# A change to a kernel

A Trainium2 kernel in raw Bass. Each change is traced through the code before it is run; then its result is given, and at the end why.

## The inputs

From the reference program:

~~~python
kernel_name = 'mk_conv_attn_hybrid_d4_conv_nchw1024_r4_a5df83'
~~~

The reference program's inputs, by name, type and shape:

~~~text
x: float32 [4, 256, 16, 16]
L0_conv_w1: float32 [64, 256, 1, 1]
L0_conv_gn1_scale: float32 [64]
L0_conv_gn1_bias: float32 [64]
L0_conv_w_off: float32 [27, 64, 3, 3]
L0_conv_b_off: float32 [27]
L0_conv_w2: float32 [64, 64, 3, 3]
L0_conv_gn2_scale: float32 [64]
L0_conv_gn2_bias: float32 [64]
L0_conv_w3: float32 [256, 64, 1, 1]
L0_conv_gn3_scale: float32 [256]
L0_conv_gn3_bias: float32 [256]
L1_conv_in_proj_w: float32 [768, 256]
L1_conv_in_proj_b: float32 [768]
L1_conv_dw_w: float32 [256, 1, 3]
L1_conv_dw_b: float32 [256]
L1_conv_dbc_w: float32 [34, 256]
L1_conv_dbc_b: float32 [34]
L1_conv_A_log: float32 [2, 8]
L1_conv_Dparam: float32 [2]
L1_conv_mobius: float32 [2, 4]
L1_conv_out_proj_w: float32 [256, 256]
L1_conv_out_proj_b: float32 [256]
L2_attn_w_qkv: float32 [256, 768]
L2_attn_w_proj: float32 [256, 256]
L2_attn_b_proj: float32 [256]
L2_ffn_gate_w: float32 [8, 256]
L2_ffn_w1: float32 [8, 512, 256]
L2_ffn_w2: float32 [8, 256, 512]
L2_ffn_w3: float32 [8, 512, 256]
L3_attn_Wq: float32 [256, 256]
L3_attn_Wk: float32 [256, 256]
L3_attn_Wv: float32 [256, 256]
L3_attn_Wo: float32 [256, 256]
L3_attn_bo: float32 [256]
L3_ffn_Wg: float32 [256, 8]
L3_ffn_W1: float32 [8, 256, 1024]
L3_ffn_W2: float32 [8, 256, 1024]
L3_ffn_W3: float32 [8, 1024, 256]
~~~

## The kernel

This version passes the check below. Parts that the changes do not touch are left out, as marked.

~~~python
from contextlib import ExitStack
import numpy as np
import concourse.bass as bass
from concourse import mybir
F32 = mybir.dt.float32
BF16 = mybir.dt.bfloat16
I32 = mybir.dt.int32
U32 = mybir.dt.uint32
ACT = mybir.ActivationFunctionType
ALU = mybir.AluOpType
AX_X = mybir.AxisListType.X
P = 128
B, C, HW = 4, 256, 16
N = HW * HW
TOK = B * N
CT = C // P
NT = N // P
TT = TOK // P
CB = 64
TAPS = 9
S = 8
HEADS = 2
AH, HD = 16, 16
E = 8
QUARTER = P // 4
MAXBLK = ((2 * TOK + E * (QUARTER - 1)) // QUARTER + 3) // 4
BANK = 512
class GroupNorm:
    def __init__(self, name, sb, sem, parts, cols, eps):
# ... lines 30 to 34 left out
        self.var = sb(f"{name}_var", [parts, cols])
        self.sd = sb(f"{name}_sd", [parts, cols])
# ... lines 37 to 39 left out
        self.s_moments = sem(f"{name}_moments")
        self.s_grouped = sem(f"{name}_grouped")
        self.s_var = sem(f"{name}_var")
        self.s_sd = sem(f"{name}_sd")
# ... lines 44 to 46 left out
    def partition_moments(self, dve):
# ... lines 48 to 50 left out
        last.then_inc(self.s_moments, 1)
        dve.wait_ge(self.s_moments, 1)
        dve.tensor_tensor(self.square[:], self.moments[:, :, 0], self.moments[:, :, 0],
                          ALU.mult).then_inc(self.s_moments, 1)
        dve.wait_ge(self.s_moments, 2)
        dve.tensor_tensor(self.moments[:, :, 1], self.moments[:, :, 1], self.square[:],
                          ALU.add).then_inc(self.s_moments, 1)
    def group_mean(self, pe, psum, averaging):
        pe.wait_ge(self.s_moments, 3)
        pe.matmul(psum, averaging, self.moments[:].rearrange("p c k -> p (c k)"),
                  start=True, stop=True).then_inc(self.s_grouped, 1)
    def variance(self, dve, psum):
# ... lines 63 to 68 left out
        dve.scalar_tensor_tensor(self.var[:], self.group[:, :, 1], self.eps, self.square[:],
                                 ALU.add, ALU.subtract).then_inc(self.s_var, 1)
    def deviation(self, act):
        act.wait_ge(self.s_var, 3)
        act.activation(self.sd[:], self.var[:], ACT.Sqrt).then_inc(self.s_sd, 1)
    def affine(self, dve, gamma=None, beta=None):
        dve.wait_ge(self.s_sd, 1)
        dve.reciprocal(self.scale[:], self.sd[:]).then_inc(self.s_affine, 1)
# ... lines 77 to 89 left out
class PixelOrder:
    def __init__(self, sb, sem, k, room):
# ... lines 92 to 107 left out
        self.before = take(NT, N)
# ... lines 109 to 119 left out
        self.steps = 0
    def load(self, sp, k):
        for dst, name in ((self.mobius[:], "mobius"), (self.z, "z"), (self.before, "before"), (self.iota, "iota_n")):
            sp.dma_start(dst, k.dram[name]).then_inc(self.s_in, 16)
    def root(self, act):
# ... lines 125 to 127 left out
        act.activation(self.det[:, 1, :], self.det[:, 0, :], ACT.Sqrt).then_inc(self.s_det, 1)
    def step(self, dve, ins):
        self.steps += 1
        ins.then_inc(self.s_mob, 1)
        dve.wait_ge(self.s_mob, self.steps)
    def coefficients(self, dve):
# ... lines 134 to 141 left out
        self.step(dve, dve.reciprocal(det[:, 2, :], det[:, 1, :]))
        self.step(dve, dve.tensor_tensor(mob[:], mobius[:], det[:, 2, :].unsqueeze(2).broadcast_to([P, HEADS, 4]), ALU.mult))
# ... lines 144 to 155 left out
    def quotient(self, dve, h):
# ... lines 157 to 164 left out
        self.step(dve, dve.reciprocal(DI, DR))
        self.step(dve, dve.tensor_tensor(self.value[:, h, :], RE, DI, ALU.mult))
    def rank(self, dve):
        for h in range(HEADS):
            for t in range(NT):
                own, i = self.value[:, h, N + t:N + t + 1], NT * h + t
                dve.tensor_scalar(self.less[:, i, :], self.value[:, h, 0:N], own, None, ALU.is_lt).then_inc(self.s_rank, 1)
# ... lines 172 to 177 left out
        dve.tensor_reduce(self.rank_of[:].rearrange("p h t -> p (h t)"), self.less, AX_X, ALU.add).then_inc(self.s_rank, 1)
# ... lines 179 to 184 left out
def deformable_conv(nc, sem, sbuf, psum, k):
    with ExitStack() as ctx:
        def sb(name, shape, dt=F32):
            return ctx.enter_context(nc.sbuf_tensor(name, shape, dt))
# ... lines 189 to 197 left out
        pair = sb("pair", [P, P])
# ... lines 199 to 217 left out
        s_w = sem("l0_weights_loaded")
# ... lines 219 to 250 left out
        def _(sp):
            sp.dma_start(w1[:], k.dram["w1"]).then_inc(s_w1, 16)
            sp.dma_start(x[:], k.dram["x"]).then_inc(s_x, 16)
            order.load(sp, k)
            for dst, src in ((pair, k.dram["pair"]), (gn64, k.dram["gn64"]), (w_off, k.dram["w_off"]), (b_off, k.dram["b_off"]),
                             (grid, k.dram["grid"]), (iota, k.dram["iota"]), (w2, k.dram["w2"]), (k.ident_sb, k.dram["ident"]),
                             (k.avg8_sb, k.dram["avg8"]), (w3, k.dram["w3"]), (gn256, k.dram["gn256"])):
                sp.dma_start(dst[:], src).then_inc(s_w, 16)
        LOADED = 16 * 11
        @block.gpsimd
        def _(pool):
            pool.memset(image[:], 0.0).then_inc(s_pad, 1)
            for b in range(B):
# ... lines 264 to 267 left out
                pool.tensor_tensor(weights[:, b % 2, 1, :, :].rearrange("p k (y x) -> p k y x", y=HW),
                                   hat[:, T, TAPS:, :].unsqueeze(3).broadcast_to([P, TAPS, HW, HW]),
                                   hat[:, T, :TAPS, :].unsqueeze(2).broadcast_to([P, TAPS, HW, HW]),
                                   ALU.mult).then_inc(s_wp, 1)
        @block.vector
        def _(dve):
# ... lines 274 to 279 left out
            dve.wait_ge(s_w, LOADED)
# ... lines 281 to 289 left out
            dve.tensor_tensor(om[:], psum[:, 5, 0:TT * 3 * TAPS].rearrange("p (t o) -> p t o", t=TT),
                              b_off[:].unsqueeze(1).broadcast_to([P, TT, 3 * TAPS]), ALU.add).then_inc(s_oms, 1)
# ... lines 292 to 294 left out
            for b in range(B):
                shape = [P, NT * 2 * TAPS, HW]
                tiles = slice(NT * b, NT * b + NT)
                dve.tensor_tensor(hat[:, tiles].rearrange("p t k i -> p (t k) i"),
                                  pos[:, tiles].rearrange("p t k -> p (t k)").unsqueeze(2).broadcast_to(shape),
                                  iota[:].unsqueeze(1).broadcast_to(shape), ALU.subtract).then_inc(s_dist, 1)
            def mask_hats(b):
                tiles = slice(NT * b, NT * b + NT)
                dve.wait_ge(s_tent, b + 1)
                dve.tensor_tensor(hat[:, tiles, TAPS:, :], hat[:, tiles, TAPS:, :],
                                  mask[:, tiles].unsqueeze(3).broadcast_to([P, NT, TAPS, HW]), ALU.mult).then_inc(s_hat, 1)
            def sampling(b):
# ... lines 307 to 310 left out
                dve.tensor_tensor(weights[:, b % 2, 0, :, :].rearrange("p k (y x) -> p k y x", y=HW),
                                  hat[:, T, TAPS:, :].unsqueeze(3).broadcast_to([P, TAPS, HW, HW]),
                                  hat[:, T, :TAPS, :].unsqueeze(2).broadcast_to([P, TAPS, HW, HW]),
# ... lines 314 to 365 left out
        def _(act):
            order.root(act)
            g1.deviation(act)
# ... lines 369 to 400 left out
            g2.deviation(act)
# ... lines 402 to 405 left out
            g3.deviation(act)
# ... lines 407 to 411 left out
            g4.deviation(act)
# ... lines 413 to 418 left out
        def _(pe):
# ... lines 420 to 427 left out
            pe.wait_ge(s_w, LOADED)
            g1.group_mean(pe, psum[:, 4, 0:2 * B], pair[:])
# ... lines 430 to 460 left out
            for b in range(B):
                for j in range(BANKS):
# ... lines 463 to 470 left out
                    for a in range(GROUP):
                        s, tap = (GROUP * j + a) // TAPS, (GROUP * j + a) % TAPS
                        for t in range(NT):
                            last = pe.transpose(psum[:, J % 4, a * N + P * t:a * N + P * t + P],
                                                weights[:, b % 2, t, tap, P * s:P * s + P], k.ident_sb[:])
# ... lines 476 to 479 left out
            g2.group_mean(pe, psum[:, 4, 0:B], pair[:])
# ... lines 481 to 489 left out
def selective_scan(nc, sem, sbuf, psum, k):
# ... lines 491 to 493 left out
    with ExitStack() as ctx:
        def sb(name, shape, dt=F32):
            return ctx.enter_context(nc.sbuf_tensor(name, shape, dt))
# ... lines 497 to 507 left out
        res, gate, x_perm, y_scan = (k.ring_late[:, i * CT * TOK:(i + 1) * CT * TOK].rearrange("p (t n) -> p t n", t=CT)
# ... lines 509 to 529 left out
        s_w = sem("l1_weights_loaded")
# ... lines 531 to 577 left out
        def _(sp):
            for dst, src in ((w_in, k.dram["w_in"]), (b_in, k.dram["b_in"]), (dw, k.dram["dw"])):
                sp.dma_start(dst[:], src).then_inc(s_w_in, 16)
            for dst, src in ((w_dbc, k.dram["w_dbc"]), (b_dbc, k.dram["b_dbc"]), (a_log, k.dram["a_log"]), (d_skip, k.dram["d_skip"]),
                             (w_out, k.dram["w_out"]), (b_out, k.dram["b_out"]), (select, k.dram["select"])):
                sp.dma_start(dst[:], src).then_inc(s_w, 16)
            for n in range(SCAN_CHUNKS):
                load_chunk(sp, k, k.dram["f2_experts"], n, 0, k.s_ring2)
# ... lines 586 to 606 left out
        def _(dve):
# ... lines 608 to 623 left out
            dve.wait_ge(s_w, LOADED)
            dve.tensor_tensor(dbc[:].rearrange("p t h j -> p t (h j)"), psum[:, 6, 0:TT * W].rearrange("p (t w) -> p t w", w=W),
                              b_dbc[:].unsqueeze(1).broadcast_to([P, TT, W]), ALU.add).then_inc(s_so, 1)
# ... lines 627 to 636 left out
            dve.reciprocal(soft[:, TMP], soft[:, AB]).then_inc(s_so, 1)
# ... lines 638 to 646 left out
            dt_wide = soft[:, DT].unsqueeze(3).broadcast_to([P, TT, HEADS, S])
            dve.tensor_tensor(rows[:, :, :, 0, 0:S], dt_wide,
                              a_neg[:].rearrange("p (h s) -> p h s", h=HEADS).unsqueeze(1).broadcast_to([P, TT, HEADS, S]),
# ... lines 650 to 687 left out
            for half in range(2):
                for h in range(HEADS):
# ... lines 690 to 695 left out
                    dve.tensor_tensor(y[:, h, cols], y[:, h, cols], gate[:, h, cols], ALU.mult).then_inc(s_y, 1)
                    dve.wait_ge(s_y, 3 * i + 2)
                    dve.tensor_tensor(y[:, h, cols], y[:, h, cols], res[:, h, cols], ALU.add).then_inc(s_y, 1)
            def add_bias(i):
# ... lines 700 to 702 left out
                dve.tensor_tensor(silu_out[:, i % DEEP, :].rearrange("p (a c) -> p a c", a=2),
                                  psum[:, i, :].rearrange("p (a c) -> p a c", a=2),
                                  b_out[:].unsqueeze(1).broadcast_to([P, 2, C]), ALU.add).then_inc(s_ob, 1)
# ... lines 706 to 715 left out
        def scanned(act, pair):
            h, half = pair // 2, pair % 2
            act.wait_ge(s_acc, S * (pair + 1))
            act.activation(y_scan[:, h, BANK * half:BANK * half + BANK], psum[:, 6 + pair % 2, :],
                           ACT.Copy).then_inc(s_ys, 1)
        @block.scalar
        def _(act):
            act.wait_ge(s_w_in, 16 * 3)
            act.activation(warm[:], b_in[:], ACT.Silu)
            def silu_in(i):
# ... lines 726 to 731 left out
                else:
                    target = (res if i < 2 * CT else gate)[:, i % CT, :]
# ... lines 734 to 739 left out
            act.wait_ge(s_w, LOADED)
# ... lines 741 to 766 left out
            for i in range(STEPS):
# ... lines 768 to 771 left out
                if i in (4, 5):
                    act.activation(gate[:, i - 4, :], gate[:, i - 4, :], ACT.Silu).then_inc(s_gate, 1)
# ... lines 774 to 783 left out
        def _(pe):
            for h in range(HEADS):
                for r in range(NT):
                    for t in range(NT):
                        last = pe.transpose(psum[:, 4 + h, N * r + P * t:N * r + P * t + P],
                                            order[:, h, t, P * r:P * r + P], k.ident_sb[:])
# ... lines 790 to 803 left out
            pe.wait_ge(s_w, LOADED)
# ... lines 805 to 811 left out
            for i in range(TT // 2):
                for a in range(2):
                    for t in range(CT):
                        last = pe.transpose(psum[:, i, C * a + P * t:C * a + P * t + P],
                                            xf[:, t, P * (2 * i + a):P * (2 * i + a) + P], k.ident_sb[:])
# ... lines 817 to 842 left out
            def sum_states(i):
                pair, s = i // S, i % S
                pe.wait_ge(s_cm, i + 1)
                if pair >= 2 and s == 0:
                    pe.wait_ge(s_ys, pair - 1)
                pe.matmul(psum[:, 6 + pair % 2, :], k.ident_sb[:], prod[:, i % DEEP, :],
                          start=(s == 0), stop=(s == S - 1)).then_inc(s_acc, 1)
            def spread(i, row, bank, done):
# ... lines 851 to 853 left out
            spread(0, 1, 2, s_bdt)
            spread(1, 1, 2, s_bdt)
            spread(0, 0, 0, s_bda)
            for i in range(STEPS):
                if i + 2 < STEPS:
                    pe.wait_ge(s_dtb, i + 1)
                    spread(i + 2, 1, 2, s_bdt)
                if i + 1 < STEPS:
                    if i >= 1:
                        pe.wait_ge(s_scan, i)
                    spread(i + 1, 0, 0, s_bda)
                if i >= 2:
                    pe.wait_ge(s_cm, i - 1)
                spread(i, 2, 4, s_bc)
# ... lines 868 to 872 left out
            for i in range(TT // 2):
                for a in range(2):
                    for t in range(CT):
                        last = pe.transpose(psum[:, i, C * a + P * t:C * a + P * t + P],
                                            k.x1[:, t].rearrange("p b n -> p (b n)")[:, P * (2 * i + a):P * (2 * i + a) + P],
                                            k.ident_sb[:])
                last.then_inc(s_x1t, 1)
            pe.wait_ge(s_ys, PAIRS)
            for i in range(TT // 2):
                pe.wait_ge(s_x1o, i + 1)
                for a in range(2):
                    for h in range(HEADS):
                        last = pe.transpose(psum[:, i, C * a + P * h:C * a + P * h + P],
                                            y_scan[:, h, P * (2 * i + a):P * (2 * i + a) + P], k.ident_sb[:])
# ... lines 887 to 904 left out
class LayerNorm:
    def __init__(self, name, sb, sem, eps):
# ... lines 907 to 909 left out
        self.var = sb(f"{name}_var", [P, TT])
        self.sd = sb(f"{name}_sd", [P, TT])
        self.rstd = sb(f"{name}_rstd", [P, TT])
        self.s_raw = sem(f"{name}_raw")
        self.s_moments = sem(f"{name}_moments")
        self.s_sd = sem(f"{name}_sd")
        self.s_rstd = sem(f"{name}_rstd")
        self.s_out = sem(f"{name}_out")
    def statistics(self, dve, t, i):
# ... lines 919 to 921 left out
            dve.wait_ge(self.s_raw, T + 1)
            last = dve.bn_aggr(self.moments[:, T, :], self.raw[:, T, :])
        last.then_inc(self.s_moments, 1)
# ... lines 925 to 934 stand in the diff
        dve.wait_ge(self.s_rstd, i + 1)
        for T in (2 * i, 2 * i + 1):
            dve.tensor_scalar(out[:, T, :], t[:, T, :], self.moments[:, T, 0:1], self.rstd[:, T:T + 1],
# ... lines 938 to 944 left out
def square_identity(pe, k, bank, times):
    for _ in range(times):
        pe.matmul(bank[:, 0:P], k.ident_sb[:], k.ident_sb[:], start=True, stop=True)
# ... lines 948 to 971 left out
def attention(nc, sem, sbuf, psum, k, w, causal, tag, prefetch):
    with ExitStack() as ctx:
        def sb(name, shape, dt=F32):
            return ctx.enter_context(nc.sbuf_tensor(f"{tag}_{name}", shape, dt))
        def sm(name):
            return sem(f"{tag}_{name}")
# ... lines 978 to 992 left out
        expo_low = k.ring_last[:, 2 * CHUNK_COLS - 2 * TOK:].rearrange("p (u j n) -> p u j n", u=2, j=2)
# ... lines 994 to 998 left out
        ln = LayerNorm(f"{tag}_ln", sb, sem, 1e-5)
        s_w = sm("weights_loaded")
# ... lines 1001 to 1044 left out
        def _(sp):
            for dst, src in ((wqkv, w["wqkv"]), (w_proj, w["w_proj"]), (b_proj, w["b_proj"])):
                sp.dma_start(dst[:], src).then_inc(s_w, 16)
            if causal:
                sp.dma_start(later[:], k.dram["later"]).then_inc(s_w, 16)
            sp.dma_start(stack_k[STACK:].rearrange("r s h n -> r (s h n)"), k.dram["ones16"]).then_inc(s_ones_rows, 16)
# ... lines 1051 to 1072 left out
        def _(pool):
            pool.memset(values[:, :, :, HD:], 1.0).then_inc(s_ones, 1)
            pool.wait_ge(s_ones, 1)
            pool.wait_ge(s_w, 16 * WEIGHTS)
            pool.wait_ge(ln.s_out, TT)
            pool.tensor_tensor(k.t[:], k.t[:], b_proj[:].unsqueeze(1).broadcast_to([P, TT, C]), ALU.add).then_inc(s_bias, 1)
# ... lines 1079 to 1099 left out
        def _(dve):
            ln.image_by_image(dve, k.t, normed)
# ... lines 1102 to 1110 left out
            def take_max(i):
# ... lines 1112 to 1121 left out
                dve.tensor_reduce(maxima[:, g, :, h], psum[:, i % 2, :].rearrange("p (t m) -> p t m", t=NT),
                                  AX_X, ALU.max).then_inc(s_mx, 1)
# ... lines 1124 to 1127 left out
            def divide(g):
                turned = psum[:, 6 + g % 2, :].rearrange("p (a h d) -> p a h d", a=NT, h=GROUP)
                dve.wait_ge(s_ct, g + 1)
                dve.reciprocal(inverse[:, g % 2], turned[:, :, :, HD]).then_inc(s_inv, 1)
                dve.wait_ge(s_inv, g + 1)
                dve.tensor_tensor(ctx_t[:, g % 2].rearrange("p a (h d) -> p a h d", d=HD), turned[:, :, :, 0:HD],
                                  inverse[:, g % 2].unsqueeze(3).broadcast_to([P, NT, GROUP, HD]), ALU.mult).then_inc(s_div, 1)
# ... lines 1135 to 1140 left out
            if causal:
                dve.wait_ge(s_w, 16 * WEIGHTS)
# ... lines 1143 to 1150 left out
            for g in range(GROUPS):
                for unit in range(UNITS):
# ... lines 1153 to 1159 left out
                    for ahead in maxima_ahead(i):
                        take_max(ahead)
            add_residual(GROUPS - 2)
            divide(GROUPS - 1)
# ... lines 1164 to 1170 stand in the diff
                               ACT.Copy).then_inc(s_hto, 1)
            def split(i):
                act.wait_ge(s_qk, i + 1)
                act.activation(part_of(i, 0), psum[:, split_bank(i), :], ACT.Copy).then_inc(s_hi, 1)
# ... lines 1175 to 1222 left out
        def _(pe):
            def turn_image(i):
                pe.wait_ge(ln.s_out, 2 * i + 2)
                for t in range(CT):
                    for a in range(2):
                        last = pe.transpose(psum[:, 4 + i, N * t + P * a:N * t + P * a + P],
                                            normed[:, 2 * i + a, P * t:P * t + P], k.ident_sb[:])
                last.then_inc(s_ht, 1)
# ... lines 1231 to 1245 left out
            square_identity(pe, k, psum[:, 0, :], 9)
            turn_image(0)
            square_identity(pe, k, psum[:, 0, :], 3)
            turn_image(1)
            square_identity(pe, k, psum[:, 0, :], 5)
            pe.wait_ge(s_w, 16 * WEIGHTS)
# ... lines 1252 to 1254 left out
            turn_image(2)
            turn_image(3)
# ... lines 1257 to 1283 left out
            def turn_maxima(g, taken):
# ... lines 1285 to 1287 left out
                for t in range(NT):
                    last = pe.transpose(psum[0:GROUP, 0, P * t:P * t + P], maxima[:, g, t, :], k.ident_sb[:])
# ... lines 1290 to 1325 left out
            def turn_contexts(g):
                pe.wait_ge(s_raw, g + 1)
                for a in range(NT):
                    for j in range(NT):
                        last = pe.transpose(psum[:, 6 + g % 2, N * a + P * j:N * a + P * j + P],
                                            raw[:, g % 2, N * j + P * a:N * j + P * a + P], k.ident_sb[:])
                last.then_inc(s_ct, 1)
            def turn_back(g):
                pe.wait_ge(s_div, g + 1)
                for a in range(NT):
                    last = pe.transpose(psum[:, 6 + g % 2, P * a:P * a + P], ctx_t[:, g % 2, a, :], k.ident_sb[:])
# ... lines 1337 to 1357 left out
            for g in range(GROUPS):
                for unit in range(UNITS):
# ... lines 1360 to 1371 left out
                    for ahead in maxima_ahead(i):
                        scores_for_max(ahead)
# ... lines 1374 to 1377 left out
CHUNK = 512
CHUNK_COLS = 2 * CT * CHUNK + CHUNK // P * C
# ... lines 1380 to 1383 left out
def load_chunk(sp, k, weights, e, part, loaded):
    place, column = CHUNK_COLS * e, CHUNK_COLS * part
    sp.dma_start(k.ring[:, place:place + CHUNK_COLS], weights[e, :, column:column + CHUNK_COLS]).then_inc(loaded[part], 16)
def experts_ffn(nc, sem, sbuf, psum, k, w, passes, s_loaded, tag, finish=None):
    STEPS = passes * MAXBLK
    assert RING_CHUNKS == E and MAXBLK % 2 == 0
    with ExitStack() as ctx:
        def sb(name, shape, dt=F32):
            return ctx.enter_context(nc.sbuf_tensor(f"{tag}_{name}", shape, dt))
        def sm(name):
# ... lines 1394 to 1400 stand in the diff
        normed = k.h[:].rearrange("p t b n -> p (t b n)").rearrange("p (t c) -> p t c", c=C)
        top = sb("top", [P, TT, E])
        top_at = sb("top_at", [P, TT, E], U32)
# ... lines 1404 to 1406 left out
        share = sb("share", [P, 4, TT])
        count = sb("count", [P, E])
        blocks = sb("blocks", [P, E])
        block_end = sb("block_end", [P, E])
# ... lines 1411 to 1414 left out
        edges = sb("edges", [P, MAXBLK])
        iota_p = sb("iota_p", [P, P])
        labels = sb("labels", [P, 2 * TT + 1])
# ... lines 1418 to 1420 left out
        label_hot = sb("label_hot", [P, 2, 2, TT, MAXBLK], BF16)
        unused = sb("unused", [P, MAXBLK])
        number = sb("number", [P, MAXBLK])
# ... lines 1424 to 1430 stand in the diff
                (3, 0): k.x1[:].rearrange("p t b n -> p (t b n)"), (3, 1): k.h[:].rearrange("p t b n -> p (t b n)")}
        w_down = sb("w_down", [P, 3, 2, CHUNK // P * C])
# ... lines 1433 to 1439 stand in the diff
        xs = sb("xs", [P, 2, C])
        x_t = sb("x_t", [P, 2, CT, P])
        silu = sb("silu", [P, 2, CHUNK])
# ... lines 1443 to 1447 left out
        ln = LayerNorm(f"{tag}_ln", sb, sem, 1e-5)
        s_w = sm("weights_loaded")
# ... lines 1450 to 1454 left out
        s_exp = sm("router_exp")
# ... lines 1456 to 1459 left out
        s_hot = sm("one_hot_rows")
        s_tile = sm("tile_labels_by_block")
        s_own = sm("row_labels_by_block")
# ... lines 1463 to 1468 stand in the diff
        s_xt = sm("x_transposed")
        s_xto = sm("x_t_out")
        s_uv = sm("up_weights_of_tiles_1_and_2_copied")
# ... lines 1472 to 1484 left out
        s_t = sm("tokens_updated")
        s_ft = sm("final_transposed")
        s_fo = sm("final_out")
# ... lines 1488 to 1493 stand in the diff
                table[0:1, 0, step % MAXBLK, tiles], [engine], min_val=0, max_val=(E - 1) * CHUNK_COLS)
            return columns
        def wait_loaded(eng, step):
# ... lines 1497 to 1506 stand in the diff
            for e in range(ATTENTION_CHUNKS, E):
                load_chunk(sp, k, w["experts"], e, 0, s_loaded)
            sp.wait_ge(ln.s_out, TT)
# ... lines 1510 to 1516 stand in the diff
                        sp.wait_ge(s_loaded[1], 16 * e)
                    if e < E - 1:
                        done = sp.value_load(free_at[0:1, e:e + 1], min_val=1, max_val=4 * MAXBLK)
                        sp.wait_ge(s_dn, done)
                    else:
                        sp.wait_ge(s_dn, 4 * MAXBLK)
# ... lines 1523 to 1528 left out
            if finish is not None:
                for i in range(TT // 2):
                    sp.wait_ge(s_fo, i + 1)
                    sp.dma_start(finish[i], k.x1[:, :, i, :]).then_inc(s_st, 16)
# ... lines 1533 to 1539 stand in the diff
            pool.wait_ge(s_slot, 1)
            pool.wait_ge(s_nd, 32)
            def load_x(step):
                j, b = step % MAXBLK, step % 2
# ... lines 1544 to 1547 left out
            def store_y(step):
                j, b = step % MAXBLK, step % 2
                pool.wait_ge(s_y, step + 1)
                if step < STEPS - MAXBLK:
                    pool.dma_start(k.earlier_y[P * j:P * j + P], y[:, b, :]).then_inc(s_yd[b], 16)
                else:
                    pool.indirect_dma_start(out=k.rows_out, out_offset=bass.IndirectOffsetOnAxis(ap=to_row[:, j:j + 1], axis=0),
                                            in_=y[:, b, :], in_offset=None).then_inc(s_yd[b], 16)
            def load_earlier_y(step):
                j, b = step - MAXBLK, step % 2
# ... lines 1558 to 1562 left out
            for step in range(STEPS):
                if step + 2 < STEPS:
                    load_x(step + 2)
                if step == 2:
                    pool.wait_ge(s_to, 1)
                if step >= 2:
                    store_y(step - 2)
                if step >= MAXBLK:
# ... lines 1571 to 1574 left out
        def _(dve):
            ln.image_by_image(dve, k.t, normed)
            n = 0
            def step(ins):
                nonlocal n
                n += 1
                ins.then_inc(s_r, 1)
                dve.wait_ge(s_r, n)
# ... lines 1583 to 1594 left out
            dve.wait_ge(s_r, n)
            step(dve.tensor_copy(choice[:], top_at[:, :, 0:2]))
            every, both = [P, TT, E], [P, 2, TT, E]
            step(dve.tensor_tensor(chosen[:], iota_e[:].unsqueeze(1).unsqueeze(1).broadcast_to(both),
# ... lines 1599 to 1611 stand in the diff
                                          psum[:, 5, 0:TT * E].rearrange("p (t e) -> p t e", t=TT), ALU.mult, ALU.add))
            step(dve.tensor_tensor(taken, place.unsqueeze(1).broadcast_to(both), chosen[:], ALU.mult))
            step(dve.tensor_reduce(slot[:].rearrange("p c t -> p (c t)"), taken.rearrange("p c t e -> p (c t) e"),
                                   AX_X, ALU.add))
# ... lines 1616 to 1618 left out
            many = [P, 2 * TT, MAXBLK]
            dve.tensor_tensor(in_block.rearrange("p c t b -> p (c t) b"),
                              block_of[:].rearrange("p c t -> p (c t)").unsqueeze(2).broadcast_to(many),
                              edges[:].unsqueeze(1).broadcast_to(many), ALU.is_equal).then_inc(s_blk, 1)
            for c in range(2):
                for part in range(2):
# ... lines 1625 to 1647 stand in the diff
                dve.wait_ge(s_si, q + 1)
                dve.tensor_tensor(gated[:, b, :], silu[:, b, :], psum[:, 2 * b + 1, :], ALU.mult).then_inc(s_g, 1)
            def take_x(q):
                dve.wait_ge(s_xt, q + 1)
                dve.tensor_copy(x_t[:, q % 2].rearrange("p t n -> p (t n)"), psum[:, X_BANK, 0:C]).then_inc(s_xto, 1)
            def copy_up(q, at, tile):
                if tile == 1:
                    wait_loaded(dve, q)
                dve.tensor_copy(w_up[tile, q % 2], k.ring[:, bass.ds(at[tile - 1], 2 * CT * CHUNK)]).then_inc(s_uv, 1)
# ... lines 1657 to 1663 stand in the diff
                dve.wait_ge(s_dn, 4 * (q + 1))
                if q >= 2:
                    dve.wait_ge(s_yd[b], 16 * (q // 2))
                if q < MAXBLK:
                    dve.tensor_copy(y[:, b, :], psum[:, Y_BANK, 0:C]).then_inc(s_y, 1)
# ... lines 1669 to 1682 stand in the diff
                    take_x(q + 1)
                    copy_up(q + 1, ahead, 2)
                copy_down(q, at)
                gate(q)
                at = ahead
                if q + 2 < STEPS:
                    ahead = ring_columns(mybir.EngineType.DVE, q + 2, pair)
# ... lines 1690 to 1692 left out
            for i in range(TT // 2):
                dve.wait_ge(s_got[i], 16)
                for c in range(2):
                    for a in range(2):
                        T = 2 * i + a
                        if c:
                            dve.wait_ge(s_t, 4 * i + a + 1)
                        dve.scalar_tensor_tensor(k.t[:, T, :], got[:, T, c, :], share[:, 2 + c, T:T + 1], k.t[:, T, :],
# ... lines 1701 to 1715 stand in the diff
            def silu_of(q):
                b = q % 2
                act.wait_ge(s_up, 2 * q + 1)
                act.activation(silu[:, b, :], psum[:, 2 * b, :], ACT.Silu).then_inc(s_si, 1)
# ... lines 1720 to 1723 left out
            def copy_up(q, at):
                wait_loaded(act, q)
                act.activation(w_up[3, q % 2], k.ring[:, bass.ds(at[1], 2 * CT * CHUNK)], ACT.Copy).then_inc(s_ua, 1)
# ... lines 1727 to 1737 stand in the diff
            at = ring_columns(mybir.EngineType.Activation, 0, pair)
            copy_up(0, at)
            for q in range(STEPS):
                if q + 1 < STEPS:
                    ahead = ring_columns(mybir.EngineType.Activation, q + 1, pair)
                if q:
                    take_gated(q - 1)
                if q + 1 < STEPS:
                    copy_up(q + 1, ahead)
                silu_of(q)
                copy_down(q, at)
                at = ahead
# ... lines 1750 to 1755 left out
        def _(pe):
            def turn_image(i):
                pe.wait_ge(ln.s_out, 2 * i + 2)
                for t in range(CT):
                    for a in range(2):
                        last = pe.transpose(psum[:, i, N * t + P * a:N * t + P * a + P],
                                            normed[:, 2 * i + a, P * t:P * t + P], k.ident_sb[:])
                last.then_inc(s_ht, 1)
            def gate_logits(i):
                pe.wait_ge(s_hto, i + 1)
                for a in range(2):
                    T = 2 * i + a
                    for t in range(CT):
                        last = pe.matmul(psum[:, LOGITS_BANK + i, E * a:E * a + E], h_t[:, t, P * T:P * T + P], gate_w[:, t, :],
                                         start=(t == 0), stop=(t == CT - 1))
                last.then_inc(s_lg, 1)
            square_identity(pe, k, psum[:, 3, :], 9)
# ... lines 1773 to 1783 stand in the diff
            for T in range(TT):
                last = pe.matmul(psum[:, 6, 0:E], earlier[:, 1, :], either[:, T, :], start=(T == 0), stop=(T == TT - 1))
            last.then_inc(s_count, 1)
            ranks = psum[:, 5, 0:TT * E]
            pe.matmul(ranks, earlier[:, 0, :], either[:].rearrange("p t e -> p (t e)"), start=True, stop=False)
            for T in range(TT - 1):
# ... lines 1790 to 1795 stand in the diff
                for T in range(TT):
                    if T % (TT // 2) == 0:
                        pe.wait_ge(s_hot, 2 * c + T // (TT // 2) + 1)
                    for value in range(2):
# ... lines 1800 to 1806 stand in the diff
                if q:
                    pe.wait_ge(s_xto, q)
                for t in range(CT):
                    last = pe.transpose(psum[:, X_BANK, P * t:P * t + P], xs[:, b, P * t:P * t + P], k.ident_sb[:])
# ... lines 1811 to 1828 left out
            def turn_gated(q):
                b = q % 2
                pe.wait_ge(s_g, q + 1)
                for a in range(CHUNK // P):
                    last = pe.transpose(psum[:, G_BANK + b, P * a:P * a + P], gated[:, b, P * a:P * a + P], k.ident_sb[:])
                last.then_inc(s_gt, 1)
            def down(q, at):
# ... lines 1836 to 1847 left out
                        last = pe.matmul(psum[rows, Y_BANK, 0:C], gated_t[:, b, P * a + QUARTER * tile:P * a + QUARTER * tile + QUARTER],
                                         w_down[:, tile - 1, b, C * a:C * a + C], start=first, stop=final,
                                         tile_position=(0, QUARTER * tile))
# ... lines 1851 to 1859 stand in the diff
            for q in range(1, STEPS):
                ahead = ring_column(q)
                turn_gated(q - 1)
                if q + 1 < STEPS:
                    turn_x(q + 1)
                up(q, ahead)
                down(q - 1, at)
                at = ahead
            turn_gated(STEPS - 1)
            down(STEPS - 1, at)
            if finish is not None:
                for i in range(TT // 2):
                    pe.wait_ge(s_t, 4 * (i + 1))
                    for t in range(CT):
                        for a in range(2):
                            last = pe.transpose(psum[:, i, N * t + P * a:N * t + P * a + P],
                                                k.t[:, 2 * i + a, P * t:P * t + P], k.ident_sb[:])
# ... lines 1877 to 1879 left out
def _host_arrays(inputs):
# ... lines 1881 to 1886 left out
        return np.repeat(v[..., None], B, axis=-1)
# ... lines 1888 to 1899 left out
    a["ident"] = np.eye(P, dtype=np.float32)
    a["pair"] = np.kron(np.eye(P // 2), np.full((2, 2), 0.5)).astype(np.float32)
    a["avg8"] = np.kron(np.eye(P // 8), np.full((8, 8), 0.125)).astype(np.float32)
    n = np.arange(N).reshape(NT, P)
    taps = np.arange(TAPS)
# ... lines 1905 to 1907 left out
    a["grid"] = np.tile(grid, (1, B, 1)).astype(np.float32)
    a["iota"] = np.tile(np.arange(HW, dtype=np.float32), (P, 1))
# ... lines 1910 to 1918 left out
    side = np.linspace(-1.0, 1.0, HW, dtype=np.float32)
# ... lines 1920 to 1922 left out
    a["before"] = (np.arange(N) < n.T[:, :, None]).astype(np.float32)
    a["iota_n"] = np.tile(np.arange(N, dtype=np.float32), (P, 1))
    order = np.arange(P)
    forbid = np.float32(-1e30)
    above = np.where(order[None, :] > order[:, None], forbid, 0.0)
    a["later"] = np.concatenate([np.zeros((P, P)), above], 1).astype(np.float32)
# ... lines 1929 to 1941 left out
        chunks = first.shape[2] // CHUNK
        return np.concatenate([cols(m, c, part) for c in range(chunks) for part, m in enumerate((first, second, last))], -1)
    a["f2_gate"] = tiles(f["L2_ffn_gate_w"].T)
    a["f2_experts"] = experts(*(f["L2_ffn_" + n].transpose(0, 2, 1) for n in ("w1", "w3", "w2")))
# ... lines 1946 to 1952 stand in the diff
    a["labels"] = np.concatenate([np.tile(P * tile_and_choice.reshape(1, -1), (P, 1)), np.arange(P)[:, None]], 1).astype(np.float32)
    a["own_slot"] = (2 * TOK + P + np.arange(MAXBLK * P).reshape(MAXBLK, P).T).astype(np.float32)
    a["steps"] = np.tile(np.concatenate([[-1.0], np.arange(QUARTER, TOK, QUARTER)]).astype(np.float32), (P, 1))
    a["earlier"] = np.stack([order[:, None] < order[None, :], np.ones((P, P))], 1).astype(bf16)
    a["ones16"] = np.ones((MAXROWS, SLOTS_G * GROUP * N)).astype(bf16)
    rows = np.arange(96)[:, None]
    a["select"] = np.repeat((rows % 32 == np.arange(3 * S))[:, :, None], P, 2).astype(bf16)
    return {n: np.ascontiguousarray(m) for n, m in a.items()}
def build(nc, k, out):
    with ExitStack() as ctx:
        def sem(name):
            return ctx.enter_context(nc.semaphore(name))
        def sb(name, shape, dt=F32):
            return ctx.enter_context(nc.sbuf_tensor(name, shape, dt))
        psum = ctx.enter_context(nc.psum_tensor("psum", [P, 8, BANK], F32))
        k.ident_sb = sb("ident_sb", [P, P])
# ... lines 1969 to 1973 left out
        k.ring = sb("ring", [P, RING_CHUNKS * CHUNK_COLS])
        k.ring_late = k.ring[:, SCAN_CHUNKS * CHUNK_COLS:]
        k.ring_last = k.ring[:, ATTENTION_CHUNKS * CHUNK_COLS:]
        k.rows_in = nc.dram_tensor("rows_in", (2 * TOK, C), F32, kind="Internal").ap()
        k.earlier_y = nc.dram_tensor("earlier_y", (MAXBLK * P, C), F32, kind="Internal").ap()
        k.rows_out = nc.dram_tensor("rows_out", (2 * TOK + MAXBLK * P, C), F32, kind="Internal").ap()
        k.s_ring2 = [sem("layer_2_experts_loaded")]
        k.s_ring3 = [sem("layer_3_first_chunks_loaded"), sem("layer_3_second_chunks_loaded")]
        a2 = dict(wqkv=k.dram["a2_wqkv"], w_proj=k.dram["a2_w_proj"], b_proj=k.dram["a2_b_proj"])
        a3 = dict(wqkv=k.dram["a3_wqkv"], w_proj=k.dram["a3_w_proj"], b_proj=k.dram["a3_b_proj"])
        f2 = dict(gate=k.dram["f2_gate"], experts=k.dram["f2_experts"])
        f3 = dict(gate=k.dram["f3_gate"], experts=k.dram["f3_experts"])
# ... lines 1986 to 1988 left out
        def prefetcher(name, wanted, loaded):
            def prefetch(sp, i):
                if i < len(wanted):
                    load_chunk(sp, k, k.dram[name], wanted[i], 0, loaded)
# ... lines 1993 to 2010 left out
def _declare(nc, arrays):
    k = Shared()
    k.dram = {n[3:]: nc.dram_tensor(n, m.shape, mybir.dt.from_np(m.dtype), kind="ExternalInput").ap()
# ... lines 2014 to 2025 left out
~~~

## The check

Each version is built for the chip and then run in the instruction-level simulator with its race detector on. The run must end, and the outputs must be finite and agree with the reference within bounds. A version can fail by a data race, a semaphore race, a deadlock, NaN or inf, wrong values, a read of memory that it has not written, or a refusal by the build. The simulator fills memory that was never written with NaN and refuses most reads of bytes that still belong to an earlier tile.

## Change 1, to the kernel above

~~~diff
--- before.py
+++ after.py
@@ -925,10 +925,9 @@
         dve.wait_ge(self.s_moments, 2 * i + 1)
         dve.tensor_scalar(self.var[:, 2 * i:2 * i + 2], self.moments[:, 2 * i:2 * i + 2, 1], self.eps, None,
                           ALU.add).then_inc(self.s_moments, 1)
-    def deviation(self, act):
-        for i in range(TT // 2):
-            act.wait_ge(self.s_moments, 2 * i + 2)
-            act.activation(self.sd[:, 2 * i:2 * i + 2], self.var[:, 2 * i:2 * i + 2], ACT.Sqrt).then_inc(self.s_sd, 1)
+    def deviation(self, act, i):
+        act.wait_ge(self.s_moments, 2 * i + 2)
+        act.activation(self.sd[:, 2 * i:2 * i + 2], self.var[:, 2 * i:2 * i + 2], ACT.Sqrt).then_inc(self.s_sd, 1)
     def normalise(self, dve, t, out, i):
         dve.wait_ge(self.s_sd, i + 1)
         dve.reciprocal(self.rstd[:, 2 * i:2 * i + 2], self.sd[:, 2 * i:2 * i + 2]).then_inc(self.s_rstd, 1)
@@ -1164,7 +1163,8 @@
             add_residual(GROUPS - 1)
         @block.scalar
         def _(act):
-            ln.deviation(act)
+            for i in range(TT // 2):
+                ln.deviation(act, i)
             def take_turned(i):
                 act.wait_ge(s_ht, i + 1)
                 act.activation(h_t[:, :, N * i:N * i + N], psum[:, 4 + i, :].rearrange("p (t n) -> p t n", t=CT),
@@ -1394,7 +1394,6 @@
             return sem(f"{tag}_{name}")
         gate_w = sb("gate_w", [P, CT, E])
         iota_e = sb("iota_e", [P, E])
-        iota_b = sb("iota_b", [P, 4 * MAXBLK])
         steps = sb("steps", [P, QUARTERS])
         earlier = sb("earlier", [P, 2, P], BF16)
         h_t = k.x1[:].rearrange("p t b n -> p t (b n)")
@@ -1424,7 +1423,8 @@
         own_slot = sb("own_slot", [P, MAXBLK])
         from_row = sb("from_row", [P, MAXBLK], U32)
         to_row = sb("to_row", [P, MAXBLK], U32)
-        expert = sb("expert", [P, 4 * MAXBLK])
+        past = sb("past", [P, E - 1])
+        expert = sb("expert", [P, 1])
         table = sb("table", [P, 2, MAXBLK, 4], I32)
         own_up = sb("w_up", [P, 4, 2 * CT * CHUNK])
         w_up = {(1, 0): own_up[:, 0], (1, 1): own_up[:, 1], (2, 0): own_up[:, 2], (2, 1): own_up[:, 3],
@@ -1433,7 +1433,6 @@
         scratch = w_down[:, 0].rearrange("p b n -> p (b n)")
         over = scratch[:, 0:E * QUARTERS].rearrange("p (e n) -> p e n", e=E)
         in_block = scratch[:, 256:256 + 2 * TT * MAXBLK].rearrange("p (c t b) -> p c t b", c=2, t=TT)
-        past = scratch[:, 640:640 + 4 * MAXBLK * E].rearrange("p (j e) -> p j e", e=E)
         taken = scratch[:, 1216:1216 + 2 * TT * E].rearrange("p (c t e) -> p c t e", c=2, t=TT)
         place = scratch[:, 1344:1344 + TT * E].rearrange("p (t e) -> p t e", t=TT)
         free_at = sb("free_at", [P, E], I32)
@@ -1463,6 +1462,8 @@
         s_turn = sm("slots_turned_around")
         s_slot = sm("rows_to_gather_ready")
         s_to = sm("rows_to_store_ready")
+        s_expert = sm("expert_of_quarter_ready")
+        s_spread = sm("experts_of_quarters_spread")
         s_table = sm("table_ready")
         s_nd = sm("rows_in_dram")
         s_x = [sm("x_loaded_even"), sm("x_loaded_odd")]
@@ -1488,6 +1489,8 @@
         s_st = sm("output_stored")
         X_BANK, Y_BANK, G_BANK = 7, 6, 4
         LOGITS_BANK = 4
+        EXPERT_BANK = 4
+        TABLES = 3
         block = ctx.enter_context(nc.Block())
         def ring_columns(engine, step, tiles):
             _, columns = nc.values_load_multi_w_load_instructions(
@@ -1497,10 +1500,10 @@
             if step >= MAXBLK:
                 loads = eng.value_load(table[0:1, 1, step % MAXBLK, 3:4], min_val=16, max_val=16 * E)
                 eng.wait_ge(s_loaded[1], loads)
-                eng.wait_ge(s_table, 1)
+                eng.wait_ge(s_table, TABLES)
         @block.sync
         def _(sp):
-            for dst, src in ((gate_w, w["gate"]), (iota_e, k.dram["iota_e"]), (iota_b, k.dram["iota_b"]), (steps, k.dram["steps"]),
+            for dst, src in ((gate_w, w["gate"]), (iota_e, k.dram["iota_e"]), (steps, k.dram["steps"]),
                              (earlier, k.dram["earlier"]), (edges, k.dram["edges"]), (iota_p, k.dram["iota_p"]),
                              (labels, k.dram["labels"]), (own_slot, k.dram["own_slot"])):
                 sp.dma_start(dst[:], src).then_inc(s_w, 16)
@@ -1510,7 +1513,7 @@
             for c in range(2):
                 sp.dma_start(k.rows_in[0:2 * TOK].rearrange("(t k p) c -> k p t c", k=2, p=P)[c], normed).then_inc(s_nd, 16)
             if passes == 2:
-                sp.wait_ge(s_table, 1)
+                sp.wait_ge(s_table, TABLES)
                 sp.wait_ge(s_loaded[0], 16 * E)
                 for e in range(E):
                     if e:
@@ -1533,7 +1536,7 @@
                 sp.wait_ge(s_st, 16 * TT // 2)
         @block.gpsimd
         def _(pool):
-            pool.wait_ge(s_w, 16 * 9)
+            pool.wait_ge(s_w, 16 * 8)
             pool.wait_ge(s_blk, 1)
             pool.tensor_tensor(label_hot[:, 0].rearrange("p c t b -> p (c t) b"), in_block.rearrange("p c t b -> p (c t) b"),
                                labels[:, 0:2 * TT].unsqueeze(2).broadcast_to([P, 2 * TT, MAXBLK]), ALU.mult).then_inc(s_tile, 1)
@@ -1599,13 +1602,15 @@
                                    choice[:].rearrange("p t c -> p c t").unsqueeze(3).broadcast_to(both), ALU.is_equal))
             dve.tensor_tensor(either[:], chosen[:, 0], chosen[:, 1], ALU.add).then_inc(s_either, 1)
             dve.tensor_tensor(share[:, 0, :], top[:, :, 1], top[:, :, 0], ALU.subtract).then_inc(s_gap, 1)
-            dve.wait_ge(s_w, 16 * 9)
+            dve.wait_ge(s_w, 16 * 8)
             dve.wait_ge(s_count, 1)
             wide = [P, E, QUARTERS]
             step(dve.tensor_tensor(over, psum[:, 6, 0:E].unsqueeze(2).broadcast_to(wide),
                                    steps[:].unsqueeze(1).broadcast_to(wide), ALU.is_gt))
             step(dve.tensor_reduce(blocks[:], over, AX_X, ALU.add))
             step(dve.tensor_tensor_scan(block_end[:], unit[:], blocks[:], 0.0, ALU.mult, ALU.add))
+            step(dve.tensor_tensor(past[:], block_end[:, 0:E - 1], labels[:, 2 * TT:2 * TT + 1].broadcast_to([P, E - 1]), ALU.is_le))
+            dve.tensor_reduce(expert[:], past[:], AX_X, ALU.add).then_inc(s_expert, 1)
             step(dve.tensor_tensor(earlier_blocks[:], block_end[:], blocks[:], ALU.subtract))
             dve.wait_ge(s_rank, 1)
             step(dve.scalar_tensor_tensor(place, earlier_blocks[:].unsqueeze(1).broadcast_to(every), float(QUARTER),
@@ -1625,23 +1630,14 @@
                     tiles = slice(TT // 2 * part, TT // 2 * part + TT // 2)
                     dve.tensor_tensor(row_hot[:, c, tiles], iota_p[:].unsqueeze(1).broadcast_to([P, TT // 2, P]),
                                       at_row[:, c, tiles].unsqueeze(2).broadcast_to([P, TT // 2, P]), ALU.is_equal).then_inc(s_hot, 1)
+            dve.wait_ge(s_spread, 1)
+            spread = psum[:, EXPERT_BANK, 0:4 * MAXBLK]
+            dve.tensor_scalar(table[:, 0].rearrange("p j l -> p (j l)"), spread, float(CHUNK_COLS), None, ALU.mult).then_inc(s_table, 1)
+            dve.tensor_scalar(table[:, 1].rearrange("p j l -> p (j l)"), spread, 1.0, 16.0, ALU.add, ALU.mult).then_inc(s_table, 1)
+            dve.tensor_copy(free_at[:], block_end[:]).then_inc(s_table, 1)
             dve.wait_ge(s_turn, 1)
             dve.tensor_scalar(from_row[:], psum[:, 7, 0:MAXBLK], float(-P), 0.0, ALU.add, ALU.max).then_inc(s_slot, 1)
             step(dve.tensor_copy(number[:], psum[:, 7, 0:MAXBLK]))
-            wide = [P, 4 * MAXBLK, E]
-            step(dve.tensor_tensor(past, block_end[:].unsqueeze(1).broadcast_to(wide),
-                                   iota_b[:].unsqueeze(2).broadcast_to(wide), ALU.is_le))
-            step(dve.tensor_reduce(expert[:], past, AX_X, ALU.add))
-            step(dve.tensor_scalar(expert[:], expert[:], float(E - 1), None, ALU.min))
-            step(dve.tensor_scalar(table[:, 0].rearrange("p j l -> p (j l)"), expert[:], float(CHUNK_COLS), None, ALU.mult))
-            step(dve.tensor_scalar(table[:, 1].rearrange("p j l -> p (j l)"), expert[:], 1.0, 16.0, ALU.add, ALU.mult))
-            dve.tensor_copy(free_at[:], block_end[:]).then_inc(s_table, 1)
-            step(dve.scalar_tensor_tensor(unused[:], number[:], float(P), own_slot[:], ALU.is_lt, ALU.mult))
-            dve.scalar_tensor_tensor(to_row[:], number[:], float(-P), unused[:], ALU.add, ALU.add).then_inc(s_to, 1)
-            dve.wait_ge(s_exp, 1)
-            step(dve.tensor_scalar(share[:, 1, :], share[:, 0, :], 1.0, None, ALU.add))
-            step(dve.reciprocal(share[:, 2, :], share[:, 1, :]))
-            step(dve.tensor_tensor(share[:, 3, :], share[:, 0, :], share[:, 2, :], ALU.mult))
             def gate(q):
                 b = q % 2
                 dve.wait_ge(s_up, 2 * q + 2)
@@ -1657,7 +1653,7 @@
             def copy_down(q, at):
                 if q >= 2:
                     dve.wait_ge(s_dn, 4 * (q - 1))
-                dve.wait_ge(s_table, 1)
+                dve.wait_ge(s_table, TABLES)
                 dve.tensor_copy(w_down[:, 0, q % 2, :], k.ring[:, bass.ds(at[0] + 2 * CT * CHUNK, CHUNK // P * C)]).then_inc(s_dv, 1)
             def take_y(q):
                 b = q % 2
@@ -1669,14 +1665,20 @@
                 else:
                     dve.wait_ge(s_ey[b], 16 * ((q - MAXBLK) // 2 + 1))
                     dve.tensor_tensor(y[:, b, :], earlier_y[:, b, :], psum[:, Y_BANK, 0:C], ALU.add).then_inc(s_y, 1)
-            dve.wait_ge(s_table, 1)
+            dve.wait_ge(s_table, TABLES)
             dve.wait_ge(s_loaded[0], 16 * E)
             pair = slice(1, 3)
             at = ring_columns(mybir.EngineType.DVE, 0, pair)
-            ahead = ring_columns(mybir.EngineType.DVE, 1, pair)
             copy_up(0, at, 1)
             copy_up(0, at, 2)
             take_x(0)
+            ahead = ring_columns(mybir.EngineType.DVE, 1, pair)
+            step(dve.scalar_tensor_tensor(unused[:], number[:], float(P), own_slot[:], ALU.is_lt, ALU.mult))
+            dve.scalar_tensor_tensor(to_row[:], number[:], float(-P), unused[:], ALU.add, ALU.add).then_inc(s_to, 1)
+            dve.wait_ge(s_exp, 1)
+            step(dve.tensor_scalar(share[:, 1, :], share[:, 0, :], 1.0, None, ALU.add))
+            step(dve.reciprocal(share[:, 2, :], share[:, 1, :]))
+            step(dve.tensor_tensor(share[:, 3, :], share[:, 0, :], share[:, 2, :], ALU.mult))
             for q in range(STEPS):
                 if q + 1 < STEPS:
                     copy_up(q + 1, ahead, 1)
@@ -1701,15 +1703,17 @@
                                                  ALU.mult, ALU.add).then_inc(s_t, 1)
         @block.scalar
         def _(act):
-            ln.deviation(act)
+            ln.deviation(act, 0)
             for i in range(TT // 2):
+                if i + 1 < TT // 2:
+                    ln.deviation(act, i + 1)
                 act.wait_ge(s_ht, i + 1)
                 act.activation(h_t[:, :, N * i:N * i + N], psum[:, i, :].rearrange("p (t n) -> p t n", t=CT),
                                ACT.Copy).then_inc(s_hto, 1)
             act.wait_ge(s_gap, 1)
             act.activation(share[:, 0, :], share[:, 0, :], ACT.Exp).then_inc(s_exp, 1)
             act.activation(silu[:, 0, 0:1], k.ident_sb[:, 0:1], ACT.Silu)
-            act.wait_ge(s_w, 16 * 9)
+            act.wait_ge(s_w, 16 * 8)
             act.wait_ge(s_blk, 1)
             act.activation(label_hot[:, 1].rearrange("p c t b -> p (c t b)"), in_block.rearrange("p c t b -> p (c t b)"),
                            ACT.Copy, scale=labels[:, 2 * TT:2 * TT + 1]).then_inc(s_own, 1)
@@ -1727,11 +1731,11 @@
             def copy_down(q, at):
                 if q >= 2:
                     act.wait_ge(s_dn, 4 * (q - 1))
-                act.wait_ge(s_table, 1)
+                act.wait_ge(s_table, TABLES)
                 for tile in (2, 3):
                     act.activation(w_down[:, tile - 1, q % 2, :],
                                    k.ring[:, bass.ds(at[tile - 2] + 2 * CT * CHUNK, CHUNK // P * C)], ACT.Copy).then_inc(s_da, 1)
-            act.wait_ge(s_table, 1)
+            act.wait_ge(s_table, TABLES)
             act.wait_ge(s_nd, 32)
             act.wait_ge(s_loaded[0], 16 * E)
             pair = slice(2, 4)
@@ -1773,11 +1777,11 @@
             turn_image(0)
             square_identity(pe, k, psum[:, 3, :], 3)
             turn_image(1)
-            pe.wait_ge(s_w, 16 * 9)
+            pe.wait_ge(s_w, 16 * 8)
             gate_logits(0)
             turn_image(2)
+            turn_image(3)
             gate_logits(1)
-            turn_image(3)
             gate_logits(2)
             gate_logits(3)
             pe.wait_ge(s_either, 1)
@@ -1790,6 +1794,8 @@
                 last = pe.matmul(ranks[:, E * (T + 1):].rearrange("p (t e) -> p t e", e=E), earlier[:, 1, :],
                                  either[:, T:T + 1, :].broadcast_to([P, TT - 1 - T, E]), start=False, stop=(T == TT - 2))
             last.then_inc(s_rank, 1)
+            pe.wait_ge(s_expert, 1)
+            pe.transpose(psum[:, EXPERT_BANK, 0:P], expert[:].broadcast_to([P, P]), k.ident_sb[:]).then_inc(s_spread, 1)
             pe.wait_ge(s_own, 1)
             pe.wait_ge(s_tile, 1)
             for c in range(2):
@@ -1800,7 +1806,6 @@
                         last = pe.matmul(psum[:, 7, 0:MAXBLK], row_hot[:, c, T, :], label_hot[:, value, c, T],
                                          start=(c == 0 and T == 0 and value == 0), stop=(c == 1 and T == TT - 1 and value == 1))
             last.then_inc(s_turn, 1)
-            pe.wait_ge(s_table, 1)
             def turn_x(q):
                 b = q % 2
                 pe.wait_ge(s_x[b], 16 * (q // 2 + 1))
@@ -1851,9 +1856,10 @@
                 last.then_inc(s_dn, 4)
             def ring_column(q):
                 return pe.value_load(table[0:1, 0, q % MAXBLK, 0:1], min_val=0, max_val=(E - 1) * CHUNK_COLS)
+            pe.wait_ge(s_table, TABLES)
             pe.wait_ge(s_slot, 1)
-            square_identity(pe, k, psum[:, 6, :], 12)
             at = ring_column(0)
+            square_identity(pe, k, psum[:, 6, :], 8)
             turn_x(0)
             up(0, at)
             turn_x(1)
@@ -1946,7 +1952,6 @@
     a["f3_gate"] = tiles(f["L3_ffn_Wg"])
     a["f3_experts"] = experts(*(f["L3_ffn_" + n] for n in ("W1", "W2", "W3")))
     a["iota_e"] = np.tile(np.arange(E, dtype=np.float32), (P, 1))
-    a["iota_b"] = np.tile(np.arange(4 * MAXBLK, dtype=np.float32), (P, 1))
     a["edges"] = np.tile(np.arange(0, MAXBLK * P, P, dtype=np.float32), (P, 1))
     a["iota_p"] = np.tile(np.arange(P, dtype=np.float32), (P, 1))
     tile_and_choice = 1 + 2 * np.arange(TT)[None, :] + np.arange(2)[:, None]
~~~

### Trace

1. The diff, hunk by hunk.
 - `LayerNorm.deviation` takes `i`; attention's scalar block loops over it.
 - `iota_b` goes (tile, DMA, host array). The `s_w` waits change from 16*9 to 16*8 on Pool, DVE, ACT and PE.
 - `past` becomes an own tile [P, 7], `expert` becomes [P, 1], and the scratch view of `past` goes.
 - New semaphores `s_expert` and `s_spread`; new constants `EXPERT_BANK = 4` and `TABLES = 3`. Waits on `s_table` change from 1 to 3.
 - DVE computes `past` and `expert` after `block_end`. `table` comes from PSUM bank 4, and it and `free_at` are written ahead of `dve.wait_ge(s_turn, 1)`.
 - `unused`, `to_row` and the `share` steps move behind `take_x(0)`; the second `ring_columns` moves too.
 - The FFN's ACT interleaves `deviation(i + 1)` with the `h_t` copies.
 - PE: `turn_image(3)` precedes `gate_logits(1)`; a transpose into bank 4 is added; `pe.wait_ge(s_table, 1)` moves down to before `s_slot`; the 12 warm-up matmuls become 8, after `ring_column(0)`.

2. `s_w` count. The list is `gate_w, iota_e, steps, earlier, edges, iota_p, labels, own_slot`: 8 DMAs, 128 in all. The four printed waits ask for 16 * 8 = 128. This closes for the printed lines.

3. Deviation. In the FFN, ACT issues deviations 0 and 1, then waits `s_ht >= 1`. Could deviation 1 need something behind the `h_t` copy? It waits `s_moments >= 4`, which DVE raises without the copies; the earlier code ran all four deviations before any copy. At i = 3 no deviation is added, so all four run. Attention's loop expands to the same instructions as before.

4. PE's early order. `turn_image(3)` writes bank 3, last used by PE's own `square_identity`. It waits `s_out >= 8`, which comes from DVE's normalisation through deviation 3. ACT issues deviation 3 at i = 2, before `act.wait_ge(s_ht, 3)`; before that it needs only `s_ht >= 2`, which `turn_image(1)` gives. No cycle forms.

5. Sizes and values. MAXBLK = ((2048 + 248)//32 + 3)//4 = 74//4 = 18, so there are 72 quarters, below P = 128. `past[p, e]` is `block_end[:, 0:7] <= p`, since `labels[:, 16]` is `np.arange(P)` as fp32. The sum is at most 7, which replaces the old `min` with E - 1. For p = 0 it is 0, because `steps[0] = -1` gives every expert at least one quarter; for p past the end it is 7. Transposing `expert[:].broadcast_to([P, P])` puts `expert[j]` in column j of every partition. Columns 0 to 71 are read. The largest offset is 7 * 3072 = 21504, exact in fp32 and equal to the declared `max_val`.

6. Order of those instructions. `block_end` is stepped, `past` is stepped, `expert` increments `s_expert`, and PE waits for it. `labels` is covered by DVE's `s_w` wait. The transpose writes PSUM with fp32, which the Trainium skill allows. VectorE reads one PSUM operand and writes int32 to SBUF.

7. Bank 4. Does the transpose overrun image 0's logits? `top` and `choice` are finished on DVE before `either` and the later steps that lead to `s_expert`. The next writer, `turn_gated(0)` into `G_BANK + 0 = 4`, comes after PE's `s_table >= 3`, and the two reads of `spread` carry increments 1 and 2. That bank closes.

8. Semaphore `s_table`. DVE increments it after `table[:, 0]`, `table[:, 1]` and `free_at`. Printed waits ask for all 3, so each sees all three tables written. SP reads `free_at` after its wait.

9. Deadlock around `s_spread`. PE raises `s_rank`, then waits `s_expert`; DVE raises `s_expert` before waiting `s_rank`. PE then waits `s_own` and `s_tile`, which need `s_blk`, raised by DVE ahead of its `s_spread` wait. `s_hot` is also ahead of it. No cycle.

10. The moved `s_to`. It now needs `take_x(0)`, hence `s_xt >= 1`, hence `turn_x(0)` and `load_x(0)`. Pool waits `s_to` only at `step == 2`. `load_x(4)` is issued just ahead of that wait; even if it needs a third `s_xt`, PE's q = 1 trip gets there through `gate(0)`, which DVE reaches after `s_to`. `number` and `share` remain DVE-only until `s_to`, and `s_exp` comes from ACT before its table wait. No cycle is visible.

11. What the removed PE wait covered. Before: `number` was copied from `psum[:, 7, 0:MAXBLK]` inside `step`, and only then did DVE reach the `s_table` increment. PE's `s_table` wait therefore ordered the copy before any later PE write. Now `s_table` reaches 3 before `dve.wait_ge(s_turn, 1)`, so it says nothing about bank 7. Does another wait cover both reads of bank 7?
 - First read: `from_row`, which increments `s_slot`.
 - Second read: `step(dve.tensor_copy(number[:], psum[:, 7, 0:MAXBLK]))`, which increments `s_r` only, and DVE alone is shown waiting on that.
 - PE: `pe.wait_ge(s_table, TABLES)`, `pe.wait_ge(s_slot, 1)`, `ring_column(0)`, 8 matmuls into bank 6, then `turn_x(0)`.

12. `turn_x(0)` waits `s_x[0] >= 16`; its `s_xto` wait is under `if q:` and is skipped. It then writes `psum[:, X_BANK, P * t:P * t + P]` with `X_BANK = 7`, columns 0 to 255, over columns 0 to 17 that `number` reads. Could `s_x[0]` carry the order? Pool waits `s_slot >= 1` and `s_nd >= 32` before its loads; `s_slot` is raised when `from_row` completes, before `number` completes. The `s_to` wait, which would cover it, stands at step 2 and itself follows `take_x(0)`. Part of `load_x` is left out, but no printed increment available to it for step 0 follows `number`.

13. So DVE's read of bank 7 and PE's transpose into it have no ordering path. In time the gather takes about 2 µs by the Trainium skill's DMA page, so the copy would normally win and the values would be right. That is a delay, not an order. The PSUM page asks for a semaphore guard by bank and quadrant when TensorE writes beside a VectorE read, and this pair also shares bytes.

14. Remaining places. `in_block` in `w_down[:, 0]` is overwritten by DVE only after `s_turn`, which follows `s_tile` and `s_own`. ACT's earlier copies go to `w_down[:, 1:3]` and `w_up[3]`; the `h_t` readers finished before `s_expert`, and ACT waits `s_nd`. The place of `row_hot` is left out. Bank 6 was read as counts before `s_expert`.

15. Forecast. Arithmetic, counts and waits on the table hold. The fault is the read of `number` in bank 7, which lost its cover when `s_table` moved above it; `s_slot` stands one instruction too early. The path is missing on every schedule, so the race detector should report PE's `turn_x(0)` against that copy. The doubt left is whether the detector needs the two to meet in time.

Verdict before the run: it fails with a data race (chance of passing: 14 in 100).

### Result

The version failed with a data race.

~~~text
PsumBankConflict: PSUM bank conflict (core 0): PE WRITE(psum) and the earlier DVE READ(psum) both use PSUM bank 7, partitions 0-31, and nothing orders them: the earlier instruction is DVE instruction #513 and engine PE is only synchronized with DVE instructions through #512.
Prior Instruction I-3730 : DVE TensorCopy out=[dt.float32@f2_number_set:[[18, 128], [1, 18]]] in=[dt.float32@psum_set+3584:[[4096, 128], [1, 18]]]  update:S[f2_router_steps]++1
Current Instruction I-5545 :  PE Matmult wait:S[f2_x_loaded_even]>=16 out=[dt.float32@psum_set+3584:[[4096, 128], [1, 128]]] in=[dt.float32@ident_sb_set:[[128, 128], [1, 128]], dt.float32@f2_xs_set:[[512, 128], [1, 128]]] start_tensor_calc=True stop_tensor_calc=True is_transpose=True tile_size=(128, 128) tile_position=(0, 0) 
~~~

## Trying a fix

Steps 11 to 13 found this fault. DVE #513 is the copy of 18 columns into `number`; PE is ordered only through #512, `from_row`, by `s_slot`. I-5545 is the transpose of `turn_x(0)` into bank 7. Reading `number` before `from_row` makes `s_slot` cover both reads.

~~~diff
--- before.py
+++ after.py
@@ -1637,6 +1637,6 @@
             dve.tensor_copy(free_at[:], block_end[:]).then_inc(s_table, 1)
             dve.wait_ge(s_turn, 1)
+            step(dve.tensor_copy(number[:], psum[:, 7, 0:MAXBLK]))
             dve.tensor_scalar(from_row[:], psum[:, 7, 0:MAXBLK], float(-P), 0.0, ALU.add, ALU.max).then_inc(s_slot, 1)
-            step(dve.tensor_copy(number[:], psum[:, 7, 0:MAXBLK]))
             def gate(q):
                 b = q % 2
~~~

`step` waits for the copy before `from_row` is issued, so PE's existing `s_slot` wait follows both reads. No count or tile changes, and neither read needs the other, so no cycle is added. The remaining risk is a fault hidden behind this one: ACT's table wait no longer follows `s_turn`, and the place of `row_hot` is left out. The printed writes show no conflict, so passing is likely. Chance of passing: 87 in 100.

The patched version passed the check.

The run confirms that both reads of bank 7 now precede PE's transpose, and shows no second fault; the patched version was not run on a chip. The patch cures the fault with the existing `s_slot` wait and keeps every part of the change. It gives up one overlap: `from_row`, and with it Pool's wait on `s_slot`, now stands behind the completed copy. The forecast left open the place of `row_hot`, which is not printed; the check reported nothing there.

## Why change 1 failed

The PSUM page of the Trainium skill gives the rule: a TensorE write and a VectorE read of one bank and quadrant need a semaphore guard. Before the change, `pe.wait_ge(s_table, 1)` gave it, because DVE raised `s_table` only after the copy into `number`. A chip has the same missing order, and a collision there raises an error and can give wrong reads. The x gather's latency, about 2 µs by the DMA page, likely hides it in most runs; not run.

The trace in hindsight. Steps 11 to 13 decided it, and they hold: they name the very pair reported.

Step 10 is false in one clause, that `share` remains DVE-only until `s_to`: ACT's Exp reads and writes `share[:, 0, :]`. `s_gap` and `s_exp` order that access, so its conclusion stands.

Step 15's doubt, whether the detector needs the accesses to meet in time, is settled: the message reports that nothing orders them. Steps 12 and 14 rested partly on left-out lines, the rest of `load_x` and the place of `row_hot`. The message bears out that the former added no order after the copy, and the patched version passed with no report against the latter.

To carry over. When a semaphore's increments are moved earlier on an engine, list every access that the old increment covered, and check that each, the last one included, is still ordered before the next conflicting access by another engine. In PSUM, unordered accesses by two different engines to one bank and quadrant conflict even where their bytes differ.
